# A change to a kernel

A Trainium2 kernel in raw Bass. Each change is traced through the code before it is run; then its result is given, and at the end why.

## The inputs

From the reference program:

~~~python
kernel_name = 'mk_pixart_seq_d2_seqx_r4_a295e5'
~~~

The reference program's inputs, by name, type and shape:

~~~text
x: float32 [16, 256, 256]
cond_1024: float32 [16, 256]
ctx_1024: float32 [16, 256, 256]
L0_xcond_w_ada: float32 [256, 2304]
L0_xcond_b_ada: float32 [2304]
L0_xcond_w_qkv: float32 [256, 768]
L0_xcond_b_qkv: float32 [768]
L0_xcond_w_so: float32 [256, 256]
L0_xcond_b_so: float32 [256]
L0_xcond_w_q: float32 [256, 256]
L0_xcond_b_q: float32 [256]
L0_xcond_w_kv: float32 [256, 512]
L0_xcond_b_kv: float32 [512]
L0_xcond_w_co: float32 [256, 256]
L0_xcond_b_co: float32 [256]
L0_xcond_w_m1: float32 [256, 2048]
L0_xcond_b_m1: float32 [2048]
L0_xcond_w_m2: float32 [1024, 256]
L0_xcond_b_m2: float32 [256]
L1_xcond_Wq: float32 [256, 256]
L1_xcond_bq: float32 [256]
L1_xcond_Wkv: float32 [256, 512]
L1_xcond_bkv: float32 [512]
L1_xcond_Wp: float32 [256, 256]
L1_xcond_bp: float32 [256]
L1_xcond_Wss_q: float32 [256, 512]
L1_xcond_bss_q: float32 [512]
L1_xcond_Wss_kv: float32 [256, 512]
L1_xcond_bss_kv: float32 [512]
~~~

## The kernel

This version passes the check below. Parts that the changes do not touch are left out, as marked.

~~~python
from contextlib import ExitStack
import concourse.bass as bass
import concourse.mybir as mybir
F32 = mybir.dt.float32
F16 = mybir.dt.float16
BF16 = mybir.dt.bfloat16
ALU = mybir.AluOpType
ACT = mybir.ActivationFunctionType
# ... lines 9 to 18 stand in the diff
        self.waited = {e: {} for e in self.queue}
        self.count, self.sems, self.marks = {}, {}, {}
        self.clock = {e: 0.0 for e in self.queue}
        self.busy = {e: 0.0 for e in self.queue}
# ... lines 23 to 29 stand in the diff
            self.count[name] = 0
        return self.sems[name]
    def op(self, engine, emit, signal=None, by=1, ns=60.0, after=0.0):
# ... lines 33 to 35 left out
        self.step_end = max(self.step_end, end)
# ... lines 37 to 39 left out
        s = self.sem(signal)
        self.count[signal] += by
        self.done[signal, self.count[signal]] = end
        self.queue[engine].append(lambda e: emit(e).then_inc(s, by))
        return (signal, self.count[signal])
    def wait(self, engine, *marks):
        for mark in marks:
            name, value = mark
            self.clock[engine] = max(self.clock[engine], self.done[mark])
            if self.waited[engine].get(name, 0) >= value:
                continue
            self.waited[engine][name] = value
            s = self.sems[name]
            self.queue[engine].append(lambda e, s=s, v=value: e.wait_ge(s, v))
class Ring:
    def __init__(self, tiles, done):
        self.done = done
        self.tiles, self.free = tiles, [[] for _ in tiles]
        self.idle = list(range(len(tiles)))
        self.free_at = [0.0] * len(tiles)
    def ready(self):
        return bool(self.idle)
    def take(self):
        i = min(self.idle, key=lambda j: self.free_at[j])
        self.idle.remove(i)
        return i, self.tiles[i], self.free[i]
    def release(self, i, *marks):
        self.idle.append(i)
        self.free_at[i] = max([self.done[m] for m in marks], default=0.0)
        self.free[i] = list(marks)
def build(nc, A, out):
    B, L, C = A["x"].shape
    H = 16
    D = C // H
    TOP = 16
    SHIFT = 64
    HID = A["L0_xcond_w_m2"].shape[0]
    CC = C // P
    LT = L // P
    HC = HID // P
# ... lines 80 to 83 left out
    with ExitStack() as ctx:
        prog = Program(nc, ctx)
        op, wait = prog.op, prog.wait
        def sb(name, shape, dt):
            return ctx.enter_context(nc.sbuf_tensor(name, shape, dt))
        def ring(name, n, shape, dt):
# ... lines 90 to 100 stand in the diff
        bias_src = {"ada": "L0_xcond_b_ada", "qkv": "L0_xcond_b_qkv", "so": "L0_xcond_b_so",
# ... lines 102 to 105 left out
        bias_at, rows = {}, 0
# ... lines 107 to 109 left out
        NBR = rows
        bias_rows = sb("bias_rows", [NBR, P], F32)
        bias_col = sb("bias_col", [P, NBR], F32)
        q_bias = sb("q_bias", [P, 3 * CC], F32)
        half_bias = sb("half_bias", [P, HC], F32)
        W = {}
        for name, src, k, n, scale in (
# ... lines 117 to 120 left out
            ("Wkv", "L1_xcond_Wkv", CC, 2 * C, 1.0), ("Wp", "L1_xcond_Wp", CC, C, 1.0),
# ... lines 122 to 133 stand in the diff
        cond_s = sb("cond_s", [P, CC, B], F32)
        ada = sb("ada", [P, NA, B], F32)
        gate_bias = sb("gate_bias", [P, 3 * CC, B], F32)
# ... lines 137 to 143 stand in the diff
        rstd_ring = ring("rstd", 4, [P, 3, LT], F32)
        norm_ring = ring("normed", 2, [P, LT, C], F32)
        full_ring = ring("full", 3, [P, CC, L], F32)
        pair_ring = ring("pair", 4, [P, 2, CC, L], F16)
        self_parts = ring("self_parts", 2, [P, 2, CC, L], F16)
        top_parts = ring("top_parts", 1, [P, 2, CC, L], F16)
# ... lines 150 to 171 stand in the diff
                    name=name, tile=halves, base=base,
                    q=halves["q"][base:base + NR + 1, :, :], k=halves["k"][base:base + NR + 1, :, :],
# ... lines 174 to 199 stand in the diff
            return op("dve", emit, signal, ns=((n or cols(o)) + 66) / 0.96)
        def dve_tt(o, a, b, f, signal=None):
            return dve(o, lambda e: e.tensor_tensor(o, a, b, f), signal)
# ... lines 203 to 209 stand in the diff
            return dve(o, lambda e: e.match_replace(o, what, i, -FAR), signal)
# ... lines 211 to 217 stand in the diff
        def pool_ts(o, a, s1, s2, f0, f1, signal=None):
            return op("pool", lambda e: e.tensor_scalar(o, a, s1, s2, f0, f1), signal,
                      ns=(300 if cols(o) == L else 160) + cols(o) / 1.2)
        def prologue():
# ... lines 222 to 261 left out
            for j, name in enumerate(("qkv", "q", "bq")):
                dve_ts(q_bias[:, CC * j:CC * (j + 1)], bias_col[:, bias_at[name]:bias_at[name] + CC],
                       QSCALE, None, ALU.mult, ALU.bypass)
# ... lines 265 to 274 stand in the diff
            def staged(src, k, n):
                i = turn_no[0] % 2
                turn_no[0] += 1
# ... lines 278 to 314 stand in the diff
                    n = min(width, w["n"] - n0)
                    si, view, landed = staged(w["src"][:, :, n0:n0 + n], w["k"], n)
                    hi, lo = w["hi"][:, :, n0:n0 + n], w["lo"][:, :, n0:n0 + n]
                    parts = [(0, n, w["scale"])]
                    if name == "qkv":
                        parts = [(max(0, a - n0), min(n, b - n0), s) for a, b, s in
                                 ((0, C, QSCALE), (C, 3 * C, 1.0)) if max(n0, a) < min(n0 + n, b)]
                    wait("act", landed)
# ... lines 323 to 325 left out
                    for a, b, s in parts:
# ... lines 327 to 333 stand in the diff
                    X_ring.tiles.append(stage[i][:, j:j + LT * C].rearrange("p (t c) -> p t c", t=LT))
# ... lines 335 to 337 left out
        def held(*rings):
            while not all(r.ready() for r in rings):
                yield
            at = max(min(r.free_at[i] for i in r.idle) for r in rings)
            if at > prog.now:
                prog.step_end = max(prog.step_end, at)
                yield
                yield from held(*rings)
        def due(*marks):
            at = max(prog.done[m] for m in marks)
            if at > prog.now:
                prog.step_end = max(prog.step_end, at)
                yield
        def together(*steps):
            left = [len(steps)]
            def run(g):
# ... lines 354 to 362 stand in the diff
        def layer_norm(src, src_marks, scale, shift, eps, result):
            yield from due(*src_marks)
            yield from held(stats_ring, mv_ring, rstd_ring, norm_ring)
            si, stats, sfree = stats_ring.take()
            mi, mv, mfree = mv_ring.take()
            ri, rstd, rfree = rstd_ring.take()
# ... lines 369 to 378 left out
            wait("pool", m, prog.marks["const2"], *rfree, *nfree)
# ... lines 380 to 397 left out
            wait("pe", m, *bfree)
# ... lines 399 to 407 left out
        def split(bi, bank, mark, affine, result):
# ... lines 409 to 425 stand in the diff
            full_ring.release(fi, m2)
            result.update(pair=pair, index=pi, marks=[m, m2])
            yield
        def project(bank_at, w, cols, pair, chunks, signal):
            for k in range(chunks):
                for n, (a, b) in enumerate((("hi", 0), ("hi", 1), ("lo", 0))):
                    last = k == chunks - 1 and n == 2
                    m = mm(bank_at, w[a][:, k, cols], pair[:, b, k, :], k == 0 and n == 0, last,
                           signal if last else None)
            return m
        def to_stack(slot, which, res):
            s, name, d = slot[which], slot["name"] + which, slot["d" + which]
            wait("sp", prog.marks["const2"], *res["marks"], *slot.get("free_d" + which, []))
# ... lines 439 to 441 left out
            wait("sp", m, *slot.get("free", []))
# ... lines 443 to 446 left out
        def project_values(w, col0, h, bias, ring, v):
            yield from split_in(w)
            yield from held(bank_any, ring)
            bi, bank, bfree = bank_any.take()
            v["ring"] = ring
            v["index"], v["tile"], vfree = ring.take()
            pair = h["pair"]
# ... lines 454 to 461 stand in the diff
                        m = mm(o, pair[:, a, k, t * P:(t + 1) * P], w[b][:, k, col0:col0 + C], False, last,
# ... lines 463 to 466 left out
            v["mark"] = act(v["tile"][:, :, :, 0:D].rearrange("p t h d -> p (t h) d"),
                            bank[:, :].rearrange("p (g d) -> p g d", d=D), ACT.Copy, "act_v")
            bank_any.release(bi, v["mark"])
        def project_parts(w, col0, bias, h, pairs, res):
# ... lines 471 to 473 left out
            wait("pe", *h["marks"], w["mark"], *bfree)
# ... lines 475 to 483 left out
        def guard(slot, rm, h0, n, mark, done):
# ... lines 485 to 487 left out
            wait("pe", mark, *bfree)
            m = turn(bank[0:n * LT, 0:P], rm[:, 0:n, :, 0].rearrange("p h t -> p (h t)"), "pe_turn")
            yield
            wait("act", m, *gfree)
# ... lines 492 to 494 left out
            wait("sp", m, *slot.get(("free_dm", h0), []))
# ... lines 496 to 503 left out
        def attend_group(slot, osum, g, window, far, marks):
# ... lines 505 to 509 left out
            for h0 in range(g * G4, (g + 1) * G4, step):
# ... lines 511 to 532 left out
                wait("act", m, *pfree)
# ... lines 534 to 544 left out
            wait("act", m, *osum["free"])
            osum["mark"] = act(osum["tile"][:, g, :], obank[:, 0:L], ACT.Copy, "act_osum")
# ... lines 547 to 562 left out
        def row_maxima(slot, window, h8, done):
            q, k = slot["q"], slot["k"]
            yield from due(slot["q_mark"], slot["k_mark"])
# ... lines 566 to 589 stand in the diff
            rowmax_ring.release(ri, d["mark"])
            done[h8] = d["mark"]
        def attend(slot, window, osum):
            done = {}
# ... lines 594 to 600 left out
        def finish_attention(osum, w, scale, shift, X, result):
# ... lines 602 to 605 left out
            for t in range(LT):
# ... lines 607 to 609 left out
                wait("pe", osum["mark"], *bfree)
# ... lines 611 to 615 left out
                wait("dve", m, *rfree, *nfree)
                m2 = dve_reciprocal(rc[:, :], heads[:, :, D], "dve_norm")
                yield
                wait("dve", m2)
# ... lines 620 to 643 left out
        def add_rows(bi, bank, mark, scale, shift, X, result):
# ... lines 645 to 654 left out
            wait("pe", m, *bfree)
# ... lines 656 to 667 left out
        after_mlp, last_keys, last_query, last_osum = {}, {}, {}, {}
        top_scores, top_maxima, top_groups = [], [], []
        def roll_copy(b, tile, load, signal, src=None):
# ... lines 671 to 676 left out
        def ada_at(i, b, src=ada):
            return lambda c: src[:, 2 * i + c, b:b + 1]
        def load_part():
            for b in range(B):
                yield from held(X_ring)
                xi, X, xfree = X_ring.take()
                wait("sp", *xfree)
                m = roll_copy(b, X, True, f"x_in{xi}")
                x_of[b] = dict(index=xi, tile=X, marks=[m])
                yield
# ... lines 687 to 695 stand in the diff
                xs = x_of[b]
# ... lines 697 to 699 left out
                p = dict(q={}, k={}, v={})
# ... lines 701 to 716 stand in the diff
                slot["v"] = p["v"]
                yield
                yield from held(osum_ring)
# ... lines 720 to 729 stand in the diff
                xs = x_of[b]
# ... lines 731 to 744 left out
        def load_context(b, cm):
            ci, ct, cfree = ctx_ring.take()
            wait("sp", *cfree)
            cm["mark"] = dma(ct[:, :, :], A["ctx_1024"][b].rearrange("(t p) c -> p t c", p=P), f"ctx_in{ci}")
            cm["index"], cm["tile"] = ci, ct
# ... lines 750 to 755 stand in the diff
# ... lines 756 to 760 left out
                bi, bank, bfree = bank_any.take()
                wait("pe", cm["mark"], *bfree)
# ... lines 763 to 776 left out
        def top_scores_part():
            for b in range(B):
# ... lines 779 to 783 left out
                for h in range(H):
# ... lines 785 to 788 left out
                    wait("pe", slot["q_mark"], slot["k_mark"], *bfree)
# ... lines 790 to 837 left out
        def top_guard_part():
            for _ in range(B * NG):
                while not top_maxima:
                    yield
                b, g, ri, rm, m, far = top_maxima.pop(0)
                yield from due(m)
                done = {}
                yield from guard(top_slot[b], rm, g * G4, G4, m, done)
                rowmax_ring.release(ri, done["mark"])
                top_groups.append((b, g, far, done["mark"]))
        def top_values_part():
            for _ in range(B * NG):
# ... lines 850 to 859 left out
                if g == NG - 1:
# ... lines 861 to 863 left out
# ... lines 864 to 869 stand in the diff
                xs = x_of[b]
                X = xs["tile"]
                yield from finish_attention(top_osum[b], W["co"], ada_at(5, b),
                                            lambda c, b=b: gate_bias[:, CC + c, b:b + 1], X, xs)
# ... lines 874 to 879 stand in the diff
# ... lines 880 to 884 left out
# ... lines 885 to 930 stand in the diff
# ... lines 931 to 934 left out
                yield from add_rows(bi, bank, m, lambda c, b=b: half_gate[:, c, b:b + 1],
# ... lines 936 to 943 stand in the diff
# ... lines 944 to 949 left out
# ... lines 950 to 960 stand in the diff
                yield from held(last_q_parts)
                xs = x_of[b]
                h, q = {}, {}
                yield from layer_norm(xs["tile"], xs["marks"], ada_at(0, b, ssq), ada_at(1, b, ssq), 1e-5, h)
                yield from project_parts(W["Wq"], 0, query_bias(2), h, last_q_parts, q)
# ... lines 966 to 989 stand in the diff
                while b not in last_osum:
                    yield
                xs = x_of[b]
                X = xs["tile"]
                yield from finish_attention(last_osum[b], W["Wp"], None,
                                            lambda c: bias_col[:, bias_at["bp"] + c:bias_at["bp"] + c + 1], X, xs)
                wait("sp", *xs["marks"])
# ... lines 997 to 1011 stand in the diff
# ... lines 1012 to 1021 left out
        for name, n in prog.count.items():
            if name[:3] in ("to_", "x_o"):
                wait("sp", (name, n))
# ... lines 1025 to 1060 left out
~~~

## The check

Each version is built for the chip and then run in the instruction-level simulator with its race detector on. The run must end, and the outputs must be finite and agree with the reference within bounds. A version can fail by a data race, a semaphore race, a deadlock, NaN or inf, wrong values, a read of memory that it has not written, or a refusal by the build. The simulator fills memory that was never written with NaN and refuses most reads of bytes that still belong to an earlier tile. The race detector takes semaphore waits and drains, with what follows from them, as order. Queue order serves between TensorE's matmuls and transposes, except in the row-tile case below; on another engine it does not order a compute instruction's write after an earlier compute instruction's read, whatever the distance. It also counts as data races, when nothing orders them, two engines on one PSUM bank and 32-partition quadrant, reads included; two matmuls from different row tiles of one tiling mode into one bank and quadrant; and two Pool instructions in which different Q7 cores both read or both write the same 16 partitions, the cores being counted from each operand's start partition. A wait on an engine's compute instruction covers its earlier compute instructions. Most reads of SBUF or PSUM bytes last written under another tensor's name are refused, padding included.

## Change 1, to the kernel above

~~~diff
--- before.py
+++ after.py
@@ -9,10 +9,33 @@
 AX = mybir.AxisListType
 P = 128
 SLOT = 32
-PE_NS = 0.55
+NOUT = 2
+NPROB = 4
+NV = 3
+NX = 4
+NR_ = 3
+NFAR = 10
+E1 = 0.43
+E2 = 0.7
+T0 = 150.0
+MV = 1
+LT0 = 0
+CF = min
+CE = ("pe", "dve")
+AHEAD = 1
+LT1 = 0
+LT2 = 0
+LS0 = 0
+LS1 = 0
+LS2 = 0
+LF = 0
+LM = 0
+LL0 = 0
+LL1 = 0
+LL2 = 0
 FAR = 2.0 ** 100
 class Program:
-    TAIL = {"sp": 2000.0, "pe": 330.0, "act": 180.0, "dve": 160.0, "pool": 120.0}
+    TAIL = {"sp": 2000.0, "pe": T0 + 165.0, "act": T0 + 119.0, "dve": T0 + 92.0, "pool": T0 + 40.0}
     def __init__(self, nc, ctx):
         self.nc, self.ctx = nc, ctx
         self.queue = {"sp": [], "pe": [], "act": [], "dve": [], "pool": []}
@@ -23,7 +46,7 @@
         self.done = {}
         self.step_end = 0.0
         self.now = 0.0
-        self.parts = []
+        self.parts, self.rank = [], 0
     def sem(self, name):
         if name not in self.sems:
             self.sems[name] = self.ctx.enter_context(self.nc.semaphore(name))
@@ -90,11 +113,11 @@
             return Ring([sb(f"{name}{i}", shape, dt) for i in range(n)], prog.done)
         def psum(name, n):
             return Ring([ctx.enter_context(nc.psum_tensor(f"{name}{i}", [P, 512], F32)) for i in range(n)], prog.done)
-        bank_out = psum("bank_out", 1)
-        bank_any = psum("bank_any", 7)
+        bank_any = psum("bank_any", 8 - NOUT)
+        bank_out = psum("bank_out", NOUT)
         ident32 = sb("ident32", [P, P], F32)
         ident16 = sb("ident16", [P, P], BF16)
-        ones_row = sb("ones_row", [1, P], F16)
+        ones_row = sb("ones_row", [P, P], F16)
         minus_half = sb("minus_half", [P, LT], F32)
         NB = {"ada": 18, "qkv": 6, "so": 2, "q": 2, "kv": 4, "co": 2, "m1": 16, "m2": 2,
               "bq": 2, "bkv": 4, "bp": 2, "ssq": 4, "sskv": 4}
@@ -122,12 +145,14 @@
         ):
             W[name] = dict(src=A[src].rearrange("(k p) n -> p k n", p=P), k=k, n=n, scale=scale,
                            hi=sb(f"w_{name}_hi", [P, k, n], F16), lo=sb(f"w_{name}_lo", [P, k, n], F16))
+        vbias_hi = sb("vbias_hi", [P, C], F16)
+        vbias_lo = sb("vbias_lo", [P, C], F16)
         value_bias = {}
-        for name, src, at in (("self", "L0_xcond_b_qkv", 2 * C), ("top", "L0_xcond_b_kv", C),
-                              ("last", "L1_xcond_bkv", C)):
-            value_bias[name] = dict(src=A[src][at:at + C].rearrange("(o n) -> o n", o=1),
-                                    hi=sb(f"vb_{name}_hi", [1, C], F16),
-                                    lo=sb(f"vb_{name}_lo", [1, C], F16))
+        for i, (name, src, at) in enumerate((("self", "L0_xcond_b_qkv", 2 * C), ("top", "L0_xcond_b_kv", C),
+                                             ("last", "L1_xcond_bkv", C))):
+            row = slice(SLOT * i, SLOT * i + 1)
+            value_bias[name] = dict(src=A[src][at:at + C].rearrange("(o n) -> o n", o=1), row=row,
+                                    hi=vbias_hi[row, :], lo=vbias_lo[row, :], ones=ones_row[row, :])
         NA = NB["ada"]
         cond_T = sb("cond_T", [P, CC, B], F32)
         cond_t = sb("cond_t", [P, CC, B], F32)
@@ -137,7 +162,7 @@
         half_gate = sb("half_gate", [P, CC, B], F32)
         ssq = sb("ssq", [P, NB["ssq"], B], F32)
         sskv = sb("sskv", [P, NB["sskv"], B], F32)
-        X_ring = ring("x_tile", 4, [P, LT, C], F32)
+        X_ring = ring("x_tile", NX, [P, LT, C], F32)
         ctx_ring = ring("ctx_tile", 2, [P, LT, C], F32)
         stats_ring = ring("stats", 4, [P, LT, 6], F32)
         mv_ring = ring("mean_var", 4, [P, LT, 2], F32)
@@ -150,22 +175,22 @@
         last_k_parts = ring("last_k_parts", 1, [P, 2, CC, L], F16)
         last_q_parts = ring("last_q_parts", 1, [P, 2, CC, L], F16)
         values = {kind: ring(f"v_{kind}", n, [P, LT, H, SLOT], F32) for kind, n in
-                  (("self", 2), ("top", 2), ("last", 1))}
+                  (("soft", NV), ("top", 2))}
         tanh_ring = ring("tanh", 2, [P, 2, L], F32)
         gated_ring = ring("gated", 2, [P, 2, L], F32)
         hid_ring = ring("hid", 1, [P, 2, HC, L], F16)
-        prob_ring = ring("prob", 3, [P, 512], F32)
+        prob_ring = ring("prob", NPROB, [P, 512], F32)
         osum_ring = ring("osum", 3, [P, NG, L], F32)
         recip_ring = ring("recip", 4, [P, H], F32)
         rest_ring = ring("rest", 4, [P, L], F32)
         best_ring = ring("best", 4, [P, LT, 8], F32)
-        far_ring = ring("far", 10, [P, LT, L], BF16)
-        rowmax_ring = ring("rowmax", 3, [P, 8, LT, 8], F32)
+        far_ring = ring("far", NFAR, [P, LT, L], BF16)
+        rowmax_ring = ring("rowmax", NR_, [P, 8, LT, 8], F32)
         guard_ring = ring("guard", 3, [16, P], F16)
         NR = 3 * D
         PARTS = {"q": (0, 1, 0), "k": (0, 0, 1)}
         stacks, slots = {}, []
-        for pair_of in (("top0", "top1"), ("self0", "last0")):
+        for pair_of in (("top0", "top1"), ("soft0", "soft1")):
             halves = {w: sb(f"{w}_stack_{pair_of[0]}_{pair_of[1]}", [P, H, L], F16) for w in "qk"}
             for name, base in zip(pair_of, (0, P // 2)):
                 slots.append(dict(
@@ -174,26 +199,26 @@
                     dq=nc.dram_tensor(f"dq_{name}", (2, C, L), F16, kind="Internal").ap(),
                     dk=nc.dram_tensor(f"dk_{name}", (2, C, L), F16, kind="Internal").ap(),
                     dm=nc.dram_tensor(f"dm_{name}", (H, LT, P), F16, kind="Internal").ap()))
-        for kind in ("top", "self", "last"):
+        for kind in ("top", "soft"):
             stacks[kind] = Ring([s for s in slots if s["name"][:-1] == kind], prog.done)
         stage_cols = 4 * C
         stage = [sb(f"stage{i}", [P, stage_cols], F32) for i in range(2)]
         cond = stage[1][0:B, 0:C]
-        for i, v in enumerate(value_bias.values()):
-            v["raw"] = stage[1][0:1, (i + 1) * C:(i + 2) * C]
+        for v in value_bias.values():
+            v["raw"] = stage[1][v["row"], C:2 * C]
         def cols(o):
             return o.free_size()
         def mm(o, lhsT, rhs, start, stop, signal=None):
-            passes = 4 if lhsT.dtype == F32 else 1
-            if lhsT.dtype == F32 and lhsT.free_size() == SLOT:
-                passes = 1
+            n = cols(rhs)
+            ns = E1 * n if lhsT.dtype == F16 and n == L else E2 * n
             return op("pe", lambda e: e.matmul(o, lhsT, rhs, start=start, stop=stop), signal,
-                      ns=max(27.0, PE_NS * passes * cols(rhs)))
+                      ns=128.0 * n / L if n >= P and lhsT.free_size() == SLOT else max(27.0, ns))
         def turn(o, i, signal=None):
             n = i.partition_size()
-            return op("pe", lambda e: e.transpose(o, i, ident32[0:n, 0:n]), signal, ns=PE_NS * n)
+            return op("pe", lambda e: e.transpose(o, i, ident32[0:n, 0:n]), signal, ns=109.0 * n / P)
         def act(o, i, f, signal=None, **kw):
-            return op("act", lambda e: e.activation(o, i, f, **kw), signal, ns=70 + cols(i) / 1.2)
+            return op("act", lambda e: e.activation(o, i, f, **kw), signal,
+                      ns=51 + cols(i) / 1.2 + 93 * sum(not isinstance(v, float) for v in kw.values()))
         def dma(o, i, signal):
             return op("sp", lambda e: e.dma_start(o, i), signal, 16, ns=60.0, after=600.0)
         def dve(o, emit, signal=None, n=None):
@@ -203,7 +228,7 @@
         def dve_ts(o, a, s1, s2, f0, f1, signal=None):
             return dve(o, lambda e: e.tensor_scalar(o, a, s1, s2, f0, f1), signal)
         def dve_stt(o, a, s, b, f0, f1, signal=None):
-            return dve(o, lambda e: e.scalar_tensor_tensor(o, a, s, b, f0, f1), signal)
+            return dve(o, lambda e: e.scalar_tensor_tensor(o, a, s, b, f0, f1), signal, cols(o) + 58)
         def dve_max8(o, i, signal):
             return dve(o, lambda e: e.max(o, i), signal, cols(i))
         def dve_replace(o, what, i, signal):
@@ -211,7 +236,7 @@
         def dve_rowmax(o, i, signal):
             return dve(o, lambda e: e.tensor_reduce(o, i, AX.X, ALU.max), signal, cols(i))
         def dve_reciprocal(o, i, signal):
-            return dve(o, lambda e: e.reciprocal(o, i), signal)
+            return dve(o, lambda e: e.reciprocal(o, i), signal, 90)
         def pool_tt(o, a, b, f, signal=None):
             per = 165.0 if f == ALU.pow else 1.95
             return op("pool", lambda e: e.tensor_tensor(o, a, b, f), signal, ns=150 + per * cols(o))
@@ -265,10 +290,10 @@
             marks["bias"] = dve_ts(half_bias[:, :], bias_col[:, bias_at["m1"]:bias_at["m1"] + HC], 0.5, None,
                                    ALU.mult, ALU.bypass, "dve_pre")
             for v in value_bias.values():
-                op("dve", lambda e, v=v: e.tensor_copy(v["hi"][:, :], v["raw"]), "dve_pre")
+                op("dve", lambda e, v=v: e.tensor_copy(v["hi"], v["raw"]), "dve_pre")
             wait("dve", ("dve_pre", prog.count["dve_pre"]))
             for v in value_bias.values():
-                marks["vbias"] = dve_tt(v["lo"][:, :], v["raw"], v["hi"][:, :], ALU.subtract, "dve_pre")
+                marks["vbias"] = dve_tt(v["lo"], v["raw"], v["hi"], ALU.subtract, "dve_pre")
             yield
             stage_free = [[], [marks["cond_read"], marks["vbias"]]]
             turn_no = [0]
@@ -278,37 +303,30 @@
                 wait("sp", *stage_free[i])
                 view = stage[i][:, 0:k * n].rearrange("p (k n) -> p k n", k=k)
                 return i, view, dma(view, src, f"stage_in{i}")
-            for dst, src, bias, total in ((ada, "L0_xcond_w_ada", "ada", NA), (ssq, "L1_xcond_Wss_q", "ssq", 4),
-                                          (sskv, "L1_xcond_Wss_kv", "sskv", 4)):
-                for m0 in range(0, total, 4):
-                    n = min(4, total - m0)
-                    si, view, landed = staged(
-                        A[src].rearrange("(k p) n -> p k n", p=P)[:, :, m0 * P:(m0 + n) * P], CC, n * P)
-                    i, bank, free = bank_any.take()
-                    wait("pe", landed, marks["cond"], *free)
-                    for m in range(n):
-                        for c in range(CC):
-                            t = mm(bank[:, m * B:(m + 1) * B], view[:, c, m * P:(m + 1) * P], cond_T[:, c, :],
-                                   c == 0, c == CC - 1, "pe_pre" if (m, c) == (n - 1, CC - 1) else None)
-                    stage_free[si] = [t]
-                    at = bias_at[bias] + m0
-                    wait("dve", t)
-                    t = dve_tt(dst[:, m0:m0 + n, :], bank[:, 0:n * B].rearrange("p (m b) -> p m b", b=B),
-                               bias_col[:, at:at + n].unsqueeze(2).broadcast_to([P, n, B]), ALU.add, "dve_pre")
-                    bank_any.release(i, t)
-            wait("dve", t)
-            for i in (1, 4, 7):
-                dve_ts(ada[:, 2 * i:2 * i + 2, :], ada[:, 2 * i:2 * i + 2, :], 1.0, None, ALU.add, ALU.bypass)
-            for s in (ssq, sskv):
-                dve_ts(s[:, 0:2, :], s[:, 0:2, :], 1.0, None, ALU.add, ALU.bypass)
-            dve_ts(half_gate[:, :, :], ada[:, 16:18, :], 0.5, None, ALU.mult, ALU.bypass)
-            for j, name in enumerate(("so", "co", "m2")):
-                g = 2 * (3 * j + 2)
-                at = bias_at[name]
-                marks["ada"] = dve_tt(gate_bias[:, CC * j:CC * (j + 1), :], ada[:, g:g + 2, :],
-                                      bias_col[:, at:at + 2].unsqueeze(2).broadcast_to([P, CC, B]),
-                                      ALU.mult, "dve_pre")
-            for name in ("qkv", "so", "q", "kv", "co", "m1", "m2", "Wq", "Wkv", "Wp"):
+            def modulation(dst, src, bias, m0, n):
+                si, view, landed = staged(
+                    A[src].rearrange("(k p) n -> p k n", p=P)[:, :, m0 * P:(m0 + n) * P], CC, n * P)
+                i, bank, free = bank_any.take()
+                wait("pe", landed, marks["cond"], *free)
+                for m in range(n):
+                    for c in range(CC):
+                        t = mm(bank[:, m * B:(m + 1) * B], view[:, c, m * P:(m + 1) * P], cond_T[:, c, :],
+                               c == 0, c == CC - 1, "pe_pre" if (m, c) == (n - 1, CC - 1) else None)
+                stage_free[si] = [t]
+                at = bias_at[bias] + m0
+                wait("dve", t)
+                t = dve_tt(dst[:, m0:m0 + n, :], bank[:, 0:n * B].rearrange("p (m b) -> p m b", b=B),
+                           bias_col[:, at:at + n].unsqueeze(2).broadcast_to([P, n, B]), ALU.add, "dve_pre")
+                bank_any.release(i, t)
+                wait("dve", t)
+                return t
+            def plus_one(scale):
+                return dve_ts(scale, scale, 1.0, None, ALU.add, ALU.bypass, "dve_pre")
+            def gate(j, name):
+                g, at = 2 * (3 * j + 2), bias_at[name]
+                return dve_tt(gate_bias[:, CC * j:CC * (j + 1), :], ada[:, g:g + 2, :],
+                              bias_col[:, at:at + 2].unsqueeze(2).broadcast_to([P, CC, B]), ALU.mult, "dve_pre")
+            def weights(name):
                 w = W[name]
                 width = min(w["n"], stage_cols // w["k"] // P * P)
                 for n0 in range(0, w["n"], width):
@@ -327,7 +345,35 @@
                         t = dve_stt(lo[:, :, a:b], view[:, :, a:b], s, hi[:, :, a:b], ALU.mult, ALU.subtract,
                                     "dve_pre")
                     stage_free[si] = [t]
-                W[name]["mark"] = t
+                w["mark"] = t
+            modulation(ada, "L0_xcond_w_ada", "ada", 0, 4)
+            marks["ada_self"] = plus_one(ada[:, 2:4, :])
+            yield
+            weights("qkv")
+            yield
+            modulation(ada, "L0_xcond_w_ada", "ada", 4, 4)
+            modulation(ada, "L0_xcond_w_ada", "ada", 8, 4)
+            plus_one(ada[:, 8:10, :])
+            marks["ada_top"] = gate(0, "so")
+            yield
+            for name in ("so", "q", "kv"):
+                weights(name)
+                yield
+            modulation(ada, "L0_xcond_w_ada", "ada", 12, 4)
+            modulation(ada, "L0_xcond_w_ada", "ada", 16, 2)
+            plus_one(ada[:, 14:16, :])
+            dve_ts(half_gate[:, :, :], ada[:, 16:18, :], 0.5, None, ALU.mult, ALU.bypass, "dve_pre")
+            gate(1, "co")
+            marks["ada_mlp"] = gate(2, "m2")
+            yield
+            for name in ("co", "m1", "m2"):
+                weights(name)
+                yield
+            for dst, src, bias in ((sskv, "L1_xcond_Wss_kv", "sskv"), (ssq, "L1_xcond_Wss_q", "ssq")):
+                modulation(dst, src, bias, 0, 4)
+                marks["ada_last"] = plus_one(dst[:, 0:2, :])
+            for name in ("Wkv", "Wq", "Wp"):
+                weights(name)
                 yield
             for i in range(2):
                 for j in range(0, stage_cols, LT * C):
@@ -354,9 +400,14 @@
                 yield from g
                 left[0] -= 1
             for g in steps:
-                prog.parts.append([prog.now, run(g), False])
+                prog.parts.append([prog.now, run(g), False, prog.rank])
             while left[0]:
                 yield
+        def modulated(name):
+            while name not in prog.marks:
+                yield
+            yield from due(prog.marks[name])
+            wait("act", prog.marks[name], prog.marks["bias"])
         def split_in(w):
             while "mark" not in w:
                 yield
@@ -409,17 +460,17 @@
             fi, full, ffree = result["full"]
             pi, pair, pfree = result["taken"]
             yield
-            wait("act", mark, *ffree, *pfree)
+            wait("act", mark, *ffree)
             view = bank[:, :].rearrange("p (c l) -> p c l", c=CC)
             if affine is None:
-                act(full[:, :, :], view, ACT.Copy)
-                m = act(pair[:, 0, :, :], view, ACT.Copy, "act_split")
+                m = act(full[:, :, :], view, ACT.Copy, "act_full")
             else:
                 for c, (s, b) in enumerate(affine):
                     kw = dict(bias=b) if s is None else dict(scale=s, bias=b)
-                    act(full[:, c, :], view[:, c, :], ACT.Identity, **kw)
-                    m = act(pair[:, 0, c, :], view[:, c, :], ACT.Identity, "act_split", **kw)
+                    m = act(full[:, c, :], view[:, c, :], ACT.Identity, "act_full", **kw)
             bank_any.release(bi, m)
+            wait("act", m, *pfree)
+            m = act(pair[:, 0, :, :], full[:, :, :], ACT.Copy, "act_split")
             yield
             wait("pool", m)
             m2 = pool_tt(pair[:, 1, :, :], full[:, :, :], pair[:, 0, :, :], ALU.subtract, "pool_split")
@@ -454,8 +505,8 @@
             wait("pe", *h["marks"], w["mark"], prog.marks["const2"], *bfree)
             for t in range(LT):
                 o = bank[:, t * C:(t + 1) * C]
-                mm(o, ones_row[:, :], bias["hi"][:, :], True, False)
-                mm(o, ones_row[:, :], bias["lo"][:, :], False, False)
+                mm(o, bias["ones"], bias["hi"], True, False)
+                mm(o, bias["ones"], bias["lo"], False, False)
                 for k in range(CC):
                     for n, (a, b) in enumerate(((0, "hi"), (1, "hi"), (0, "lo"))):
                         last = k == CC - 1 and n == 2
@@ -566,24 +617,31 @@
             yield from held(rowmax_ring)
             ri, rm, rfree = rowmax_ring.take()
             step = 2 if window else 1
-            for h0 in range(h8, h8 + 8, step):
-                yield from held(bank_any)
-                bi, bank, bfree = bank_any.take()
-                wait("pe", slot["q_mark"], slot["k_mark"], *bfree)
-                for h in range(h0, h0 + step):
-                    for t in range(LT):
-                        if window:
-                            at = ((h - h0) * LT + t) * P
-                            m = mm(bank[:, at:at + P], q[0:NR, h, t * P:(t + 1) * P],
-                                   k[0:NR, h, t * P:(t + 1) * P], True, True, "pe_score")
-                        else:
-                            m = mm(bank[:, t * L:(t + 1) * L], q[0:NR, h, t * P:(t + 1) * P], k[0:NR, h, :],
-                                   True, True, "pe_score")
-                yield
-                wait("dve", m, *rfree)
-                m = dve_rowmax(rm[:, h0 - h8:h0 - h8 + step, :, 0],
-                               bank[:, :].rearrange("p (h t k) -> p h t k", h=step, t=LT), "dve_max")
-                bank_any.release(bi, m)
+            ahead = []
+            for h0 in list(range(h8, h8 + 8, step)) + [None]:
+                if h0 is not None:
+                    yield from held(bank_any)
+                    bi, bank, bfree = bank_any.take()
+                    wait("pe", slot["q_mark"], slot["k_mark"], *bfree)
+                    for h in range(h0, h0 + step):
+                        for t in range(LT):
+                            if window:
+                                at = ((h - h0) * LT + t) * P
+                                m = mm(bank[:, at:at + P], q[0:NR, h, t * P:(t + 1) * P],
+                                       k[0:NR, h, t * P:(t + 1) * P], True, True, "pe_score")
+                            else:
+                                m = mm(bank[:, t * L:(t + 1) * L], q[0:NR, h, t * P:(t + 1) * P], k[0:NR, h, :],
+                                       True, True, "pe_score")
+                    ahead.append((h0, bi, bank, m))
+                    if len(ahead) < AHEAD:
+                        continue
+                for h1, bi, bank, m in ahead[:1] if h0 is not None else list(ahead):
+                    yield from due(m)
+                    wait("dve", m, *rfree)
+                    m = dve_rowmax(rm[:, h1 - h8:h1 - h8 + step, :, 0],
+                                   bank[:, :].rearrange("p (h t k) -> p h t k", h=step, t=LT), "dve_max")
+                    bank_any.release(bi, m)
+                ahead = ahead[1:]
             d = {}
             yield
             yield from guard(slot, rm, h8, 8, m, d)
@@ -687,9 +745,7 @@
                 while b - 1 not in projected and b > 0:
                     yield
         def self_part():
-            while "ada" not in prog.marks:
-                yield
-            wait("act", prog.marks["ada"], prog.marks["bias"])
+            yield from modulated("ada_self")
             for b in range(B):
                 while b not in x_of:
                     yield
@@ -701,16 +757,16 @@
                 yield from together(
                     project_parts(w, 0, query_bias(0), h, self_parts, p["q"]),
                     project_parts(w, C, key_bias(bias_at["qkv"] + CC), h, self_parts, p["k"]),
-                    project_values(w, 2 * C, h, value_bias["self"], values["self"], p["v"]))
+                    project_values(w, 2 * C, h, value_bias["self"], values["soft"], p["v"]))
                 pair_ring.release(h["index"], *h["reads"])
                 projected[b] = p
                 yield
-        def window_part():
-            for b in range(B):
+        def window_part(first):
+            for b in range(first, B, 2):
                 while b not in projected:
                     yield
-                yield from held(stacks["self"])
-                ki, slot, _ = stacks["self"].take()
+                yield from held(stacks["soft"])
+                ki, slot, _ = stacks["soft"].take()
                 p = projected[b]
                 for which in "qk":
                     to_stack(slot, which, p[which])
@@ -720,10 +776,11 @@
                 oi, ot, ofree = osum_ring.take()
                 osum = dict(index=oi, tile=ot, free=ofree)
                 yield from attend(slot, True, osum)
-                stacks["self"].release(ki)
+                stacks["soft"].release(ki)
                 attended[b] = osum
                 yield
         def query_part():
+            yield from modulated("ada_top")
             for b in range(B):
                 while b not in attended:
                     yield
@@ -750,6 +807,7 @@
         def top_keys_part():
             while "bias" not in prog.marks:
                 yield
+            wait("act", prog.marks["bias"])
             for b in range(B):
                 yield from held(stacks["top"], ctx_ring)
                 ki, slot, _ = stacks["top"].take()
@@ -864,6 +922,7 @@
                     top_osum[b] = osum
                 yield
         def top_finish_part():
+            yield from modulated("ada_mlp")
             for b in range(B):
                 while b not in top_osum:
                     yield
@@ -874,6 +933,50 @@
                 h = {}
                 yield from layer_norm(X, xs["marks"], ada_at(7, b), ada_at(6, b), 1e-6, h)
                 mlp_in[b] = h
+        def mlp_chunk(h, n2, hid, hfree, marks):
+            yield from held(gated_ring)
+            gi, gated, gfree = gated_ring.take()
+            for n in range(n2, n2 + 2):
+                yield from held(bank_any, tanh_ring)
+                bi, bank, bfree = bank_any.take()
+                ti, th, tfree = tanh_ring.take()
+                wait("pe", *h["marks"], W["m1"]["mark"], *bfree)
+                project(bank[:, 0:L], W["m1"], slice(n * P, (n + 1) * P), h["pair"], CC, None)
+                m = project(bank[:, L:2 * L], W["m1"], slice(HID + n * P, HID + (n + 1) * P), h["pair"],
+                            CC, "pe_mlp")
+                h["reads"] = [m]
+                yield
+                wait("act", m, *tfree)
+                at = bias_at["m1"] + n
+                t = act(th[:, 0, :], bank[:, 0:L], ACT.Tanh, "act_tanh", scale=0.5, bias=half_bias[:, n:n + 1])
+                if MV:
+                    t = act(th[:, 1, :], bank[:, 0:L], ACT.Identity, "act_tanh", bias=bias_col[:, at:at + 1])
+                    yield
+                    wait("dve", t, *gfree)
+                    t = dve_stt(th[:, 0, :], th[:, 0, :], 1.0, th[:, 1, :], ALU.add, ALU.mult, "dve_mlp")
+                else:
+                    yield
+                    wait("pool", t)
+                    t = pool_ts(th[:, 1, :], th[:, 0, :], 1.0, 1.0, ALU.add, ALU.mult, "pool_tanh")
+                    yield
+                    wait("dve", t, *gfree)
+                    t = dve_stt(th[:, 0, :], bank[:, 0:L], bias_col[:, at:at + 1], th[:, 1, :], ALU.add,
+                                ALU.mult, "dve_mlp")
+                yield
+                wait("dve", t)
+                t = dve_stt(gated[:, n - n2, :], bank[:, L:2 * L], bias_col[:, at + HC:at + HC + 1],
+                            th[:, 0, :], ALU.add, ALU.mult, "dve_mlp")
+                bank_any.release(bi, t)
+                tanh_ring.release(ti, t)
+            yield
+            wait("act", t, *hfree)
+            m1 = act(hid[:, 0, n2:n2 + 2, :], gated[:, :, :], ACT.Copy, "act_split")
+            yield
+            wait("pool", m1, *hfree)
+            m2 = pool_tt(hid[:, 1, n2:n2 + 2, :], gated[:, :, :], hid[:, 0, n2:n2 + 2, :], ALU.subtract,
+                         "pool_split")
+            gated_ring.release(gi, m2)
+            marks += [m1, m2]
         def mlp_part():
             for b in range(B):
                 while b not in mlp_in:
@@ -885,46 +988,9 @@
                 yield from held(hid_ring)
                 hi_, hid, hfree = hid_ring.take()
                 marks = []
-                for n2 in range(0, HC, 2):
-                    yield from held(gated_ring)
-                    gi, gated, gfree = gated_ring.take()
-                    for n in range(n2, n2 + 2):
-                        yield from held(bank_any, tanh_ring)
-                        bi, bank, bfree = bank_any.take()
-                        ti, th, tfree = tanh_ring.take()
-                        wait("pe", *h["marks"], W["m1"]["mark"], *bfree)
-                        project(bank[:, 0:L], W["m1"], slice(n * P, (n + 1) * P), h["pair"], CC, None)
-                        m = project(bank[:, L:2 * L], W["m1"], slice(HID + n * P, HID + (n + 1) * P), h["pair"],
-                                    CC, "pe_mlp")
-                        h["read"] = m
-                        yield
-                        wait("act", m, *tfree)
-                        t = act(th[:, 0, :], bank[:, 0:L], ACT.Tanh, "act_tanh", scale=0.5,
-                                bias=half_bias[:, n:n + 1])
-                        wait("pool", t)
-                        t = pool_ts(th[:, 1, :], th[:, 0, :], 1.0, 1.0, ALU.add, ALU.mult, "pool_tanh")
-                        yield
-                        at = bias_at["m1"] + n
-                        wait("dve", t, *gfree)
-                        t = dve_stt(th[:, 0, :], bank[:, 0:L], bias_col[:, at:at + 1], th[:, 1, :], ALU.add,
-                                    ALU.mult, "dve_mlp")
-                        yield
-                        wait("dve", t)
-                        t = dve_stt(gated[:, n - n2, :], bank[:, L:2 * L], bias_col[:, at + HC:at + HC + 1],
-                                    th[:, 0, :], ALU.add, ALU.mult, "dve_mlp")
-                        bank_any.release(bi, t)
-                        tanh_ring.release(ti, t)
-                    yield
-                    wait("act", t, *hfree)
-                    m1 = act(hid[:, 0, n2:n2 + 2, :], gated[:, :, :], ACT.Copy, "act_split")
-                    wait("pool", m1, *hfree)
-                    m2 = pool_tt(hid[:, 1, n2:n2 + 2, :], gated[:, :, :], hid[:, 0, n2:n2 + 2, :], ALU.subtract,
-                                 "pool_split")
-                    gated_ring.release(gi, m2)
-                    marks = [m1, m2]
-                pair_ring.release(h["index"], h["read"])
-                yield
-                yield
+                yield from together(*[mlp_chunk(h, n2, hid, hfree, marks) for n2 in range(0, HC, 2)])
+                pair_ring.release(h["index"], *h["reads"])
+                yield from due(*marks)
                 yield from held(bank_any)
                 bi, bank, bfree = bank_any.take()
                 wait("pe", *marks, W["m2"]["mark"], *bfree)
@@ -936,8 +1002,7 @@
                                     lambda c, b=b: gate_bias[:, 2 * CC + c, b:b + 1], X, xs)
                 after_mlp[b] = True
         def last_keys_part():
-            while "ada" not in prog.marks:
-                yield
+            yield from modulated("ada_last")
             for b in range(B):
                 while b not in top_slot:
                     yield
@@ -950,11 +1015,12 @@
                 ctx_ring.release(cm["index"], h["read"])
                 yield from together(
                     project_parts(W["Wkv"], 0, key_bias(bias_at["bkv"]), h, last_k_parts, k),
-                    project_values(W["Wkv"], C, h, value_bias["last"], values["last"], v))
+                    project_values(W["Wkv"], C, h, value_bias["last"], values["soft"], v))
                 pair_ring.release(h["index"], *h["reads"])
                 last_keys[b] = k, v
                 yield
         def last_query_part():
+            yield from modulated("ada_last")
             for b in range(B):
                 while b not in after_mlp:
                     yield
@@ -966,24 +1032,21 @@
                 pair_ring.release(h["index"], *h["reads"])
                 last_query[b] = q
                 yield
-        def last_part():
-            for b in range(B):
-                while b not in last_keys:
-                    yield
-                yield from held(stacks["last"])
-                ki, slot, _ = stacks["last"].take()
+        def last_part(first):
+            for b in range(first, B, 2):
+                while b not in last_keys or b not in last_query:
+                    yield
+                yield from held(stacks["soft"])
+                ki, slot, _ = stacks["soft"].take()
                 k, slot["v"] = last_keys[b]
                 to_stack(slot, "k", k)
-                yield
-                while b not in last_query:
-                    yield
                 to_stack(slot, "q", last_query[b])
                 yield
                 yield from held(osum_ring)
                 oi, ot, ofree = osum_ring.take()
                 osum = dict(index=oi, tile=ot, free=ofree)
                 yield from attend(slot, False, osum)
-                stacks["last"].release(ki)
+                stacks["soft"].release(ki)
                 last_osum[b] = osum
         def last_finish_part():
             for b in range(B):
@@ -997,15 +1060,18 @@
                 m = roll_copy(b, X, False, f"x_out{xs['index']}")
                 X_ring.release(xs["index"], m)
         parts = prog.parts
-        parts += [[0.0, p, False] for p in (
-            prologue(), top_part(), top_scores_part(), top_guard_part(), top_values_part(), load_part(), self_part(),
-            window_part(), query_part(), top_keys_part(), top_finish_part(), mlp_part(), last_keys_part(),
-            last_query_part(), last_part(), last_finish_part())]
+        for lead, part in (
+                (0, prologue()), (LT0, top_part()), (LT1, top_scores_part()), (LT1, top_guard_part()),
+                (LT2, top_values_part()), (0, load_part()), (LS0, self_part()), (LS1, window_part(0)), (LS1, window_part(1)),
+                (0, top_keys_part()), (LS2, query_part()), (LF, top_finish_part()), (LM, mlp_part()),
+                (0, last_keys_part()), (LL0, last_query_part()), (LL1, last_part(0)), (LL1, last_part(1)), (LL2, last_finish_part())):
+            parts.append([0.0, part, False, lead])
         idle = 0
         while parts:
-            parts.sort(key=lambda e: e[0])
-            entry = parts[0]
-            prog.step_end, prog.now = 0.0, entry[0]
+            first = min(e[0] for e in parts)
+            calm = max(first, CF([prog.clock[e] for e in CE]))
+            entry = min((e for e in parts if e[0] <= calm), key=lambda e: e[0] - e[3])
+            prog.step_end, prog.now, prog.rank = 0.0, entry[0], entry[3]
             try:
                 next(entry[1])
             except StopIteration:
~~~

### Trace

1. The hunks in order.
- Header: tuning constants, new `TAIL` times, `prog.rank`.
- Rings: `bank_any` 7 to 6, `bank_out` 1 to 2, `prob` 3 to 4. Values "self" (2) and "last" (1) become "soft" (3). Slots self0/last0 become soft0/soft1.
- `ones_row` grows to [P, P]. Value biases move to rows 0, 32 and 64 of `vbias_hi` and `vbias_lo`, and `raw` to those rows of `stage[1]`.
- Cost formulas only, in `mm`, `turn`, `act`, `dve_stt` and `dve_reciprocal`.
- Prologue: `modulation`, `plus_one`, `gate` and `weights` are interleaved, with marks ada_self, ada_top, ada_mlp and ada_last.
- `modulated`; `split` makes the high half from `full`, with the new semaphore `act_full`.
- `row_maxima` gets an `ahead` list; window and last parts run twice, striding 2.
- The MLP is cut into concurrent `mlp_chunk`s, and the emission scheduler is changed.

2. Space. With D = 16 (`NR = 3 * D`, `H = 16`), C = 256; the `p (c l)` view of a 512-column bank gives L = 256, so LT = CC = 2. Per partition, `ones_row` stays at 256 bytes. Six [1, C] F16 tensors of 512 bytes become two, minus 2048. One more `prob` tile of 512 F32 adds 2048. The value tiles stay at 3. The net growth is 0 bytes. PSUM is 6 + 2 = 8 banks, the whole memory.

3. Value biases. Are the operands legal? `stage[1][v["row"], C:2*C]` sits on row 0, 32 or 64, as do `hi` and `lo`. The subtract therefore reads two SBUF inputs from one quadrant, which avoids the hang in the Trainium skill's VectorE page. `cond` uses columns 0:C, so no bytes are shared. The matmul operands `bias["ones"]` and `bias["hi"]` start on the same partition, a legal row position. Both t trips of one call use the same 32-row tile. The following K = 128 matmuls use the full array, a different tiling mode, so the named conflict between row tiles of one mode is not met. `lo` was written before any weight split on DVE, and PE waits on `w["mark"]`, a later `dve_pre` value. The fill of `ones_row` is left out; its printed consumer waits `const2`. A fill over the whole tensor would cover rows 32 and 64.

4. Prologue contents. `modulation` covers ada 0:4, 4:8, 8:12, 12:16 and 16:18. Additions fall on 2:4, 8:10 and 14:16, each after its chunk. `gate(0)` reads 4:6, `gate(1)` 10:12, `gate(2)` 16:18, all written by then. Each `modulation` ends in `wait("dve", t)`, so the in-place adds and `half_gate` are ordered behind their producer. `marks["ada_top"]` comes after the add on 8:10 on the same engine, and a wait covers earlier instructions. `ada_last` is set twice with no yield between, so readers see the second mark, which covers both sskv and ssq.

5. Staging. `stage_free[si] = [t]` holds the PE mark in `modulation` and the last DVE mark in `weights`. The next `staged` makes SP wait for it before its DMA. PE or ACT waited for the landing first, so two DMAs never fill one `stage_in` count together. That meets the DMA page's warning about intermediate counts.

6. Can `bank_any.take()` in `modulation` find no idle bank? It has no `held`, and later calls now run after yields while other parts may hold some of the 6 banks. An empty list would make `min` raise at build. The first call, for ada 0:4, precedes every self projection. The calls at 4, 8, 12, 16 and for sskv and ssq run with self, window and top work alive. Each part holds a bank for few yields: `together` in self can hold three, top scores and window one or more. Six at once is possible in principle. The printed lines do not prove it happens, so the question remains a risk.

7. `split`. ACT waits `mark, *ffree`, writes `full`, signals `act_full`, waits on it and on `pfree`, then copies into `pair[:, 0]`. The same-engine read after write has its semaphore wait. The bank is released on the last `act_full`, after both c trips. Pool waits on the copy, whose mark follows the full writes. `act_full` has ACT as its only incrementer.

8. `row_maxima` with AHEAD = 1, window, step 2. First trip h0 = 0: `ahead` has one entry, `len(ahead) < 1` is false, the reduce is emitted and the list emptied. Trip h0 = 4 repeats this with indices 4:6. The last, h0 = 6, writes 6:8. The `None` trip has nothing left, and `m` is still the final reduce mark passed to `guard`. DVE waits on the PE mark, and the bank is freed by the reduce.

9. `mlp_chunk`, with HC taken as 8 from `"m1": 16`: n2 = 0, 2, 4, 6 run together on 2 gated and 2 tanh tiles. A chunk holds its gated tile while waiting for a tanh tile, but tanh tiles are released within each n trip by a chunk that needs nothing further to do so. No cycle forms. ACT writes `th[:, 0]` and `th[:, 1]`; DVE waits on the second. It forms (tanh+1)(x+b), waits on itself, then multiplies with the gate half, and `half_gate` supplies 0.5. The bank release on that DVE mark is behind the ACT reads through the earlier wait.

10. MLP hand-over. Every chunk waits `hfree` on ACT and Pool before writing `hid`. `marks += [m1, m2]` collects all eight, and PE waits on them all. `h["reads"] = [m]` is overwritten by whichever chunk emits last, which is also the latest PE instruction, so it covers the others. The gated release on Pool's m2 is behind ACT's read through m1.

11. Shared "soft" resources. `last_keys_part` for b = 1 may take a second value tile. A value tile taken for self is freed by its window. `last_part` now takes a stack only when both `last_keys` and `last_query` exist, so it does not sit on a slot that a window needs. Two attentions can each own a `bank_out`. `osum` has 3 tiles; windows, last parts and top values draw on it, and `query_part` drains in order of b.

12. Act waits. `top_keys_part` gained `wait("act", prog.marks["bias"])`. Each ada reader starts with `modulated`, which waits ACT on its own mark and on bias. `top_finish_part` reads gate rows CC + c, written before ada_mlp. Last finish reads only `bias_col`.

13. Scheduler. `calm` is at least `first`, so the candidate list is never empty. `together` appends four-element entries, matching `e[3]`. Emission order may alter, yet each wait names an already emitted mark, so the queues have a topological order. How a finished entry is removed is left out; no verdict rests on it.

14. Weighing. No certain fault was met. The residual risks are the unguarded bank take of step 6 and the left-out fill of `ones_row`. The riskiest new access is the set of concurrent writes to `hid` and its read by PE, closed by `wait("pe", *marks, W["m2"]["mark"], *bfree)`. The forecast is a pass.

Verdict before the run: it passes the check (chance of passing: 77 in 100).

### Result

The version passed the check.

## Why change 1 passed

A near version failed with a data race:

~~~text
PsumBankConflict: PSUM bank conflict (core 0): PE WRITE(bank_out0) and the earlier Activation READ(bank_out0) both use PSUM bank 7, partitions 0-31, and nothing orders them: the earlier instruction is Activation instruction #309 and engine PE is only synchronized with Activation instructions through #308.
Prior Instruction I-17141 : ACT Activation wait:S[pe_pv]>=224 out=[dt.float32@osum2_set+768:[[1024, 128], [1, 256]]] in=[dt.float32@bank_out0_set+256:[[512, 128], [1, 256]], 0, 1, 0] func=ActivationFunctionType.Copy  update:S[act_osum]++1
[cut]
~~~

From that version to this one (the hunks that bear on the fault; 13 others are left out):

~~~diff
--- before.py
+++ after.py
@@ -10,5 +10,5 @@
 P = 128
 SLOT = 32
-NOUT = 1
+NOUT = 2
 NPROB = 4
 NV = 3
@@ -114,5 +115,5 @@
             return Ring([ctx.enter_context(nc.psum_tensor(f"{name}{i}", [P, 512], F32)) for i in range(n)], prog.done)
         bank_any = psum("bank_any", 8 - NOUT)
-        bank_out = Ring([b[:, j:j + L] for b in psum("bank_out", NOUT).tiles for j in range(0, 512, L)], prog.done)
+        bank_out = psum("bank_out", NOUT)
         ident32 = sb("ident32", [P, P], F32)
         ident16 = sb("ident16", [P, P], BF16)
~~~

The easiest place to break is the attention output bank. The change runs `window_part` and `last_part` twice each, so several attentions can be in progress, and each attention reads its output with `act(osum["tile"][:, g, :], obank[:, 0:L], ACT.Copy, "act_osum")`. What keeps this right is `bank_out = psum("bank_out", NOUT)` with `NOUT = 2`: every ring tile is a whole [P, 512] F32 tensor, one 2 KiB bank, so two holders never share a bank. PSUM is then 6 + 2 = 8 banks.

The near version had `NOUT = 1` and cut the bank into two ring tiles, `b[:, j:j + L]` with L = 256. The ring's marks protect only the half that is taken again. The message shows an Activation read of `bank_out0_set+256`, the second half, against a PE write to `bank_out0` in bank 7, with PE synchronized only through #308 while the read is #309. The write's columns are not printed; likely it went to the other half. The rule is in the message and in the Trainium skill's PSUM page: two engines on one bank and 32-partition quadrant collide, even at disjoint columns. The 13 other hunks between the versions are not printed; the diff's heading counts them as not bearing on the fault.

On a chip. No chip run of this version is shown, and a pass in the simulator leaves that open.

The trace in hindsight. The forecast was right. The trace came nearest in steps 2 and 11: 8 whole banks, and "Two attentions can each own a `bank_out`". It never said that the ring's unit must be a whole bank, so the decisive risk was only touched.

Step 12 is false in "Each ada reader starts with `modulated`". `mlp_part` reads `half_gate` and `gate_bias` without it; it waits for `mlp_in`, filled by `top_finish_part`, after the ACT wait of `modulated("ada_mlp")`.

The pass settles step 6 for this build: no `take()` met an empty ring. It also settles the `ones_row` fill of step 3 and the entry removal of step 13, both resting on left-out lines, as far as the simulator checks.

To carry over. When a PSUM ring gets more holders, check that each ring tile is a whole bank, because release marks on one half do not order another engine's access to the other half of the same bank and quadrant.
